# A change to a kernel

A Trainium2 kernel in raw Bass. Each change is traced through the code before it is run; then its result is given, and at the end why.

## The inputs

The reference program's inputs, by name, type and shape:

~~~text
x: float32 [8, 256, 1024]
itok_B_1_7: int32 [8]
itok_B_6_15: int32 [8]
L0_cond_weight: float32 [1024, 1024]
L0_cond_bias: float32 [1024]
L0_cond_lora_a_weights: float32 [8, 16, 1024]
L0_cond_lora_b_weights: float32 [8, 1024, 16]
L0_cond_scaling_factors: float32 [8]
L0_ffn_W_base: float32 [1024, 1024]
L0_ffn_b_base: float32 [1024]
L0_ffn_W_router: float32 [8, 1024]
L0_ffn_lora_A: float32 [8, 16, 1024]
L0_ffn_lora_B: float32 [8, 1024, 16]
L1_cond_base_weight: float32 [1024, 1024]
L1_cond_base_bias: float32 [1024]
L1_cond_lora_A_w: float32 [32, 16, 1024]
L1_cond_lora_B_w: float32 [32, 1024, 16]
L1_ffn_base_W: float32 [1024, 1024]
L1_ffn_router_W: float32 [8, 1024]
L1_ffn_lora_A: float32 [8, 1024, 16]
L1_ffn_lora_B: float32 [8, 16, 1024]
~~~

## The kernel

This version passes the check below. Parts that the changes do not touch are left out, as marked.

~~~python
from contextlib import ExitStack
import concourse.bass as bass
from concourse import mybir
LAYERS = 2
D = 1024
P = 128
KT = D // P
BATCH, SEQ = 8, 256
T = BATCH * SEQ
CH = 512
NCH = T // CH
BPC = CH // SEQ
TT = CH // P
R = 16
NE = 8
ER = NE * R
EXT = D + ER + NE
HX = ER + NE
NOB = -(-EXT // 512)
OBW = -(-EXT // (16 * NOB)) * 16
OB = tuple((o, min(OBW, EXT - o)) for o in range(0, EXT, OBW))
E_PITCH, HX_PITCH = (-(-n // 16) * 16 for n in (EXT, HX))
BIAS_PARTS = tuple((3 * P * i, 3 * P + (NE if i == NOB - 1 else 0)) for i in range(NOB))
RT = KT + 1
UNITS = RT * NOB
LOW = BPC * R
RHI = 2 * LOW
SROWS = RHI + 2 * NE
STACK = 3 * LOW
HALF = D // 2
KH = KT // 2
SUPER = NCH // 2
CHAIN = 13
W1, W2, W6, W5, W3, W7, W4 = range(7)
NM = 7
ORDER = tuple([(j, m) for j in (W1, W2, W6) for m in range(KH)]
              + [(j, m) for m2 in (0, 2) for j in (W5, W3) for m in (m2, m2 + 1)]
              + [(j, m) for j in (W7, W4) for m in range(KH)])
PLACE_OF = {jm: n for n, jm in enumerate(ORDER)}
B11, B21, B12, B22, T1, T2, T3, T4 = range(8)
SLOT_OF = ({B11: 0, T2: 0, T4: 0, B21: 1, T3: 1, B22: 2, B12: 3, T1: 3},
           {B11: 2, T2: 2, T4: 2, B21: 3, T3: 3, B22: 0, B12: 1, T1: 1})
READS = {W1: B11, W2: B21, W6: T2, W5: T1, W3: B22, W7: T3, W4: T4}
BEFORE = {B11: W3, B21: W5, B12: W7, B22: W4}
CHUNK_OF = {B11: (0, 0), B21: (0, 1), B12: (1, 0), B22: (1, 1)}
BANK_C11, BANK_U2, BANK_C12, BANK_C21, BANK_C22 = (0, 1, 2, 3), (4, 5, 0, 1), (2, 3, 4, 5), (0, 1, 2, 3), (4, 5, 0, 1)
S_BANK, H_BANK = 6, 7
SPLITS = (W1, W2, W4, W5, W6, W3, W7)
SUMS = (W5, W6, W3, W7)
E_ORDER = (0, 1, 4, 5, 6, 2, 3, 7)
def k_of(r):
    return r // 2 + KH * (r % 2)
def done_at(g, j, m):
    return NM * KH * g + PLACE_OF[j, m] + 1
def fused_layers(nc, xT, w0, ext, lb, a_tab, b_tab, scale_tab, ids, b0, b1, ident, smask, iota, rtail, out):
    f32, f32r = mybir.dt.float32, mybir.dt.float32r
    ALU = mybir.AluOpType
    ACT = mybir.ActivationFunctionType
    ds = bass.ds
    ctx = ExitStack()
    with ctx:
        sem_names = (
            "d_ids d_const d_w0h d_w1h d_w0a d_w0b d_lb d_adapt_a d_b d_scale d_b0 d_b1 d_bw "
            "w0h_hi w0h_lo w0_hi w0_lo ep_hi ep_lo e_hi e_lo lb_hi lb_lo acc_zero acc_half acc_done "
            "p_copied px_hi px_lo form_sum form_hi form_lo "
            "bw_hi bw_lo bwr_done bias_done bias_r_done stack_in stack_out pads_done warm_ones router_cols ones_done mul_done "
            "pe_unit pe_brow pe_bias pe_s pe_hx pe_h pe_logit pe_gate pe_m pe_out "
            "sx_done sxr_done low_hi low_lo h_done shi_done slo_done gap_done exp_done gate_done "
# ... lines 69 to 72 left out
        S = {n: ctx.enter_context(nc.semaphore(n)) for n in sem_names}
        d_w0 = [S["d_w0a"], S["d_w0b"]]
        d_e = [ctx.enter_context(nc.semaphore(f"d_e{k}")) for k in range(KT)]
        d_ep = [ctx.enter_context(nc.semaphore(f"d_ep{i}")) for i in range(2 * NOB)]
        d_xk = [ctx.enter_context(nc.semaphore(f"d_xk{i}")) for i in range(KT)]
        d_xb = [ctx.enter_context(nc.semaphore(f"d_xb{i}")) for i in range(4)]
        d_form = [ctx.enter_context(nc.semaphore(f"d_form{j}")) for j in range(NM)]
        d_ring = [ctx.enter_context(nc.semaphore(f"d_ring{i}")) for i in range(NM)]
        d_stack = [ctx.enter_context(nc.semaphore(f"d_stack{i}")) for i in range(2)]
        d_c11, d_c12, d_c21, d_c22 = ([ctx.enter_context(nc.semaphore(f"d_{n}{m}")) for m in range(KH)]
                                      for n in ("c11_", "c12_", "c21_", "c22_"))
        x_hi = [ctx.enter_context(nc.semaphore(f"x_hi{i}")) for i in range(8)]
        x_lo = [ctx.enter_context(nc.semaphore(f"x_lo{i}")) for i in range(8)]
        base = -(-nc.sbuf_base // 64) * 64
        at = [base]
        def place(name, shape, dt, offset=None):
            size = 4
            for n in shape[1:]:
                size *= n
            if offset is None:
                offset = at[0]
                at[0] += -(-size // 32) * 32
            return nc.alloc_sbuf_tensor_at(name, shape, dt, offset=offset)
# ... lines 96 to 103 left out
        E_TILE = 2 * E_PITCH * 4
# ... lines 105 to 119 left out
        px_hl = place("px_hl", [P, KT, 2, HX_PITCH], f32r)
        stack = [place(f"stack{i}", [P, D + ER], f32r) for i in range(2)]
        lb_at = at[0]
        lb_hl = place("lb_hl", [P, 2, D], f32r)
# ... lines 124 to 132 left out
        sx = place("sx", [SROWS, CH], f32)
        low_mv = [place(f"low_mv{i}", [P, CH], f32r) for i in range(2)]
        ident_sb = place("ident_sb", [P, P], f32)
        iota_sb = place("iota_sb", [P, TT, NE], f32)
# ... lines 137 to 158 left out
        ps = ctx.enter_context(nc.psum_tensor("ps", [P, 8, 512], f32))
        x1 = nc.dram_tensor("x1_scratch", (D, T), f32, kind="Internal").ap()
        bw_dram = nc.dram_tensor("bw_scratch", (LAYERS, P - 2 * LOW, 2, D + ER), f32, kind="Internal").ap()
        bwr_dram = nc.dram_tensor("bwr_scratch", (LAYERS, P - 2 * LOW, NE), f32, kind="Internal").ap()
        forms = nc.dram_tensor("form_scratch", (LAYERS, NM, P, KH, KH, 2 * P), f32, kind="Internal").ap()
        src_of, dst_of = (xT, x1), (x1, out)
        def fold_bank(r, ob):
            return (1 - r % 2) * NOB + ob
        def freed(nbytes):
            return (nbytes - 1) // E_TILE + 1
        def tokens_in(eng, g, block, k):
            l, s = g // SUPER, g % SUPER
            if s == 0 and block in (B11, B21):
                eng.wait_ge(d_xk[CHUNK_OF[block][1] * KH + k], 16 * (l + 1))
            else:
                eng.wait_ge(d_xb[block], 16 * (l + 1 if block in (B11, B21) else g + 1))
        RAW_TILE, SPLIT_TILE = CH * 4, 2 * CH * 4
        SLOTS_FROM = slot_at - x_at
        def raw_of(block, k):
            tb, half = CHUNK_OF[block]
            return x_raw[:, tb, half * KH + k, :]
        def plain(l, pair, j):
            half, cols = {W1: (0, slice(0, HALF)), W2: (1, slice(0, HALF)), W4: (1, slice(HALF, D))}[j]
            return p_raw[:, pair % 2, half, cols].rearrange("p (m n) -> p m n", m=KH)
        def by_tile(v):
            return v.rearrange("p (k b r) -> p k b r", k=KT, b=BATCH)
        def w0_starts(eng, l):
            eng.dma_start(w0_raw[:, 0, 1, 0:2 * P], w0[l, k_of(0), :, 0:2 * P]).then_inc(S["d_w0h"], 16)
            eng.dma_start(w0_raw[:, 1, 1, 0:2 * P], w0[l, k_of(1), :, 0:2 * P]).then_inc(S["d_w1h"], 16)
        block = ctx.enter_context(nc.Block())
        @block.sync
        def _(sp):
            def load_e(l, k):
                sp.dma_start(e_raw[:, k, 1, 0:EXT], ext[l, k * P:(k + 1) * P, :]).then_inc(d_e[k], 16)
            def load_first(l):
# ... lines 194 to 200 left out
                def pieces(i):
                    for ob, (o, n) in enumerate(OB):
                        k = E_ORDER[i]
                        sp.dma_start(e_raw[:, k, 1, o:o + n],
                                     ext[l, k * P:(k + 1) * P, o:o + n]).then_inc(d_ep[i * NOB + ob], 16)
# ... lines 206 to 216 left out
            def load_rest(l):
                if l:
                    g = SUPER * l - 1
                    for m in range(KH):
                        sp.wait_ge(d_c12[m], 16 * (g + 1))
                    sp.wait_ge(S["c22_done"], KH * (g + 1))
                load_e(l, 2)
                load_e(l, 3)
                if l:
                    sp.wait_ge(S["pe_m"], done_at(g, W4, KH - 1))
                load_e(l, 7)
            def load_const():
                sp.dma_start(ids_sb[:], ids).then_inc(S["d_ids"], 16)
                for dst, src in ((ident_sb, ident), (iota_sb, iota), (smask_sb, smask),
                                 (rlog[0], rtail), (rlog[1], rtail)):
                    sp.dma_start(dst[:], src).then_inc(S["d_const"], 16)
            def load_bias(l):
                sp.dma_start(b0_sb[:], b0[l]).then_inc(S["d_b0"], 16)
                sp.wait_ge(S["acc_zero"], l + 1)
                sp.dma_start(acc[0:1, :], b1[l]).then_inc(S["d_b1"], 16)
            def store_forms(l, pair, places):
                for i in places:
                    j = SPLITS[i]
                    sp.wait_ge(S["form_lo"], NM * (KH * l + pair) + i + 1)
                    sp.dma_start(forms[l, j, :, :, pair, :],
                                 f_hl[:, i, :, :, :].rearrange("p m h n -> p m (h n)").bitcast(f32)
                                 ).then_inc(d_form[j], 16)
# ... lines 244 to 264 left out
            def load_ring(l, s, n):
                j, m = ORDER[n]
                g = SUPER * l + s
                sp.wait_ge(d_form[j], 16 * KH * (l + 1))
                if s == 0 and n < NM:
                    sp.wait_ge(d_form[SPLITS[n]], 16 * KH * (l + 1))
                else:
                    sp.wait_ge(S["pe_m"], NM * KH * g + n - NM + 1)
                sp.dma_start(a_hl[:, n % NM, :, :, :].rearrange("p k h n -> p (k h n)").bitcast(f32),
                             forms[l, j, :, m, :, :].rearrange("p k n -> p (k n)")).then_inc(d_ring[n % NM], 16)
            def first_stack(l):
                tb, rows = 1, slice(LOW, 2 * LOW)
                for i, hl in enumerate((0, 1, 0)):
                    sp.dma_start(stack[tb][i * LOW:(i + 1) * LOW, :].bitcast(f32),
                                 bw_st[rows, hl, 0:D + ER].bitcast(f32)).then_inc(d_stack[tb], 16)
                sp.dma_start(rlog[tb][0:LOW, :], bwr[rows, :]).then_inc(d_stack[tb], 16)
            def load_stack(l, s, tb):
                rows = slice(tb * LOW, (tb + 1) * LOW)
                sp.wait_ge(S["d_bw"], 32 * (l + 1))
                sp.wait_ge(S["pe_out"], 16 * (SUPER * l + s - 1) + (12, 16)[tb])
                for i, hl in enumerate((0, 1, 0)):
                    sp.dma_start(stack[tb][i * LOW:(i + 1) * LOW, :].bitcast(f32),
                                 bw_dram[l, rows, hl, :]).then_inc(d_stack[tb], 16)
                sp.dma_start(rlog[tb][0:LOW, :], bwr_dram[l, rows, :]).then_inc(d_stack[tb], 16)
            def store(l, s, src, done, first, half, tb, ms):
                c = 2 * s + tb
                for m in ms:
                    sp.wait_ge(S["out_done"], 16 * (SUPER * l + s) + first + m + 1)
                    k = half * KH + m
                    sp.dma_start(dst_of[l][k * P:(k + 1) * P, c * CH:(c + 1) * CH], src(m)).then_inc(done[m], 16)
            def store_c11(l, s):
                store(l, s, lambda m: raw_of(B11, m), d_c11, 0, 0, 0, range(KH))
            def store_c12(l, s, ms):
                store(l, s, lambda m: raw_of(B12, m), d_c12, 4, 0, 1, ms)
            def store_c21(l, s):
                store(l, s, lambda m: c21[:, m, :], d_c21, 8, 1, 0, range(KH))
            def store_c22(l, s):
                store(l, s, lambda m: w57[:, m, :], d_c22, 12, 1, 1, range(KH))
# ... lines 303 to 377 left out
        def _(pe):
            def split_product(dst, w_hi, w_lo, m_hi, m_lo, start, stop, again=False):
                nc.tensor.matmul(dst, w_hi, m_hi, start=start, stop=False, skip_group_check=again)
                nc.tensor.matmul(dst, w_hi, m_lo, start=False, stop=False, skip_group_check=again)
                return nc.tensor.matmul(dst, w_lo, m_hi, start=False, stop=stop, skip_group_check=again)
            def fold_unit(r, k, ob, start, stop):
                o, n = OB[ob]
                w = [w0_hl[:, r % 2, hl, k * P:(k + 1) * P] for hl in range(2)]
                return split_product(ps[:, fold_bank(r, ob), 0:n], w[0], w[1],
                                     e_hl[:, k, 0, o:o + n], e_hl[:, k, 1, o:o + n], start, stop)
            def bias(l):
                pe.wait_ge(S["acc_done"], KT * (l + 1))
                pe.wait_ge(S["p_copied"], KT * NOB * (l + 1))
                pe.wait_ge(S["ones_done"], 1)
                bank = fold_bank(1, 0)
                for m in range(KT + 1):
                    nc.tensor.matmul(ps[:, bank, m:m + 1], acc[:, m * P:(m + 1) * P], ones_sb[:],
                                     start=True, stop=True)
                nc.tensor.matmul(ps[0:LOW + 1, bank, 2 * NE:3 * NE], pick_sb[:], acc[:, D + ER:EXT],
                                 start=True, stop=True).then_inc(S["pe_bias"], 1)
# ... lines 398 to 455 left out
            def logits(l, g, tb):
                u = 2 * g + tb
                pe.wait_ge(S["low_lo"], u + 1)
                pe.wait_ge(S["pads_done"], 4)
                if tb:
                    pe.wait_ge(d_stack[1], 64 * (g + 1))
# ... lines 462 to 465 left out
                pe.wait_ge(S["bias_r_done"], 2 * (l + 1))
                nc.tensor.matmul(ps[:, H_BANK, :], stack[tb][:, D:D + ER], low_mv[tb][:], start=False,
                                 stop=True).then_inc(S["pe_h"], 1)
                pe.wait_ge(S["sxr_done"], u + 1)
# ... lines 470 to 473 left out
            def transposes(g, tb):
                u = 2 * g + tb
                pe.wait_ge(S["h_done"], u + 1)
                pe.wait_ge(S["gate_done"], u + 1)
                for t in range(TT):
                    last = nc.tensor.transpose(ps[:, H_BANK, t * P:(t + 1) * P], gates[:, t, :], ident_sb[:])
                last.then_inc(S["pe_gate"], 1)
            def product(g, j, m, bank, start):
                n = PLACE_OF[j, m]
                block = READS[j]
                slot = SLOT_OF[g % SUPER][block]
                if m == 0:
                    pe.wait_ge(x_lo[block], KH * (g + 1))
                pe.wait_ge(d_ring[n % NM], 16 * (KH * g + n // NM + 1))
                for k in range(KH):
                    last = split_product(ps[:, bank, :], a_hl[:, n % NM, k, 0, :], a_hl[:, n % NM, k, 1, :],
                                         x_hl[:, slot, k, 0, :], x_hl[:, slot, k, 1, :],
                                         start and k == 0, k == KH - 1, not start)
                last.then_inc(S["pe_m"], 1)
            def low_and_experts(half, tb, m, bank, start=False):
                cols = slice((half * KH + m) * P, (half * KH + m + 1) * P)
                nc.tensor.matmul(ps[:, bank, :], stack[tb][:, cols], low_mv[tb][:], start=start, stop=False,
                                 skip_group_check=not start)
                split_product(ps[:, bank, :], lb_hl[:, 0, cols], lb_hl[:, 1, cols],
                              hg_hl[:, tb, 0, :], hg_hl[:, tb, 1, :], False, True, not start).then_inc(S["pe_out"], 1)
# ... lines 499 to 505 left out
                    def out_of(n):
                        return 16 * g + n
# ... lines 508 to 568 left out
        def _(act):
            def w0_split(l, buf, loads):
                act.wait_ge(d_w0[buf], loads)
                nc.scalar.copy(w0_hl[:, buf, 0, :], w0_raw[:, buf, 1, :]).then_inc(S["w0_hi"], 1)
            def e_split(l, k):
                act.wait_ge(d_e[k], 16 * (l + 1))
                nc.scalar.copy(e_hl[:, k, 0, 0:EXT], e_raw[:, k, 1, 0:EXT]).then_inc(S["e_hi"], 1)
            def first(l):
                def piece(i, ob):
                    k, (o, n) = E_ORDER[i], OB[ob]
                    act.wait_ge(d_ep[i * NOB + ob], 16 * (l + 1))
                    nc.scalar.copy(e_hl[:, k, 0, o:o + n], e_raw[:, k, 1, o:o + n]).then_inc(S["ep_hi"], 1)
                def start(r):
                    act.wait_ge(S[("d_w0h", "d_w1h")[r]], 16 * (l + 1))
                    nc.scalar.copy(w0_hl[:, r, 0, 0:2 * P], w0_raw[:, r, 1, 0:2 * P]).then_inc(S["w0h_hi"], 1)
                def rest_of(r):
                    act.wait_ge(d_w0[r], 16 * KH * l + 16)
                    nc.scalar.copy(w0_hl[:, r, 0, 2 * P:D], w0_raw[:, r, 1, 2 * P:D]).then_inc(S["w0_hi"], 1)
                if l:
                    piece(0, 0)
                    start(0)
                else:
                    start(0)
                    piece(0, 0)
                piece(0, 1)
                piece(0, 2)
                start(1)
                for ob in range(NOB):
                    piece(1, ob)
                rest_of(0)
                rest_of(1)
            def rest(l):
                for k in E_ORDER[2:]:
                    e_split(l, k)
            def p_evac(l, r):
                pair, half = r // 2, r % 2
                if half == 0 and pair >= 2:
                    act.wait_ge(S["form_lo"], NM * (KH * l + pair - 1))
                    act.wait_ge(S["form_sum"], len(SUMS) * (KH * l + pair - 1))
                    act.wait_ge(S["px_lo"], KT * l + r - 2)
                for ob, (o, n) in enumerate(OB):
                    act.wait_ge(S["pe_unit"], UNITS * l + r * NOB + ob + 1)
                    if ob == NOB - 1 and r + 2 < KT:
# ... lines 612 to 616 left out
            def form_split(l, pair):
                for i, j in enumerate(SPLITS):
                    if j in SUMS:
                        act.wait_ge(S["form_sum"], len(SUMS) * (KH * l + pair) + SUMS.index(j) + 1)
                        src = f_sum[:, i, :, 1, :]
                    else:
                        act.wait_ge(d_form[j], 16 * (KH * l + pair))
                        src = plain(l, pair, j)
                    nc.scalar.copy(f_hl[:, i, :, 0, :], src).then_inc(S["form_hi"], 1)
            def s_split(l, c):
                nc.scalar.copy(s_hl[:, :, 0:LOW].rearrange("p k (j r) -> p k j r", j=BPC),
                               a_raw[:, c * BPC:(c + 1) * BPC, :, :].rearrange("p j k r -> p k j r")
                               ).then_inc(S["shi_done"], 1)
# ... lines 630 to 645 left out
            def t1_split(g, ks):
                slot = SLOT_OF[g % SUPER][T1]
                for k in ks:
                    act.wait_ge(S["t1_done"], KH * g + k + 1)
                    nc.scalar.copy(x_hl[:, slot, k, 0, :], x_sum[:, slot, k, 1, :]).then_inc(x_hi[T1], 1)
            def t2_split(g):
                act.wait_ge(S["pe_m"], done_at(g, W1, KH - 1))
                for k in range(KH):
                    act.wait_ge(S["t2_done"], KH * g + k + 1)
                    nc.scalar.copy(x_hl[:, SLOT_OF[g % SUPER][T2], k, 0, :], c21[:, k, :]).then_inc(x_hi[T2], 1)
            def t3_split(g):
                act.wait_ge(S["pe_m"], done_at(g, W2, KH - 1))
                for k in range(KH):
                    act.wait_ge(S["t3_done"], KH * g + k + 1)
                    nc.scalar.copy(x_hl[:, SLOT_OF[g % SUPER][T3], k, 0, :], w57[:, k, :]).then_inc(x_hi[T3], 1)
            def t4_split(g):
                slot = SLOT_OF[g % SUPER][T4]
                for k in range(KH):
                    act.wait_ge(S["t4_done"], KH * g + k + 1)
                    nc.scalar.copy(x_hl[:, slot, k, 0, :], x_sum[:, slot, k, 1, :]).then_inc(x_hi[T4], 1)
            def adapters(l, g, tb, more):
                u = 2 * g + tb
                act.wait_ge(S["pe_s"], u + 1)
                nc.scalar.copy(sx[RHI:SROWS, :], ps[RHI:SROWS, S_BANK, :]).then_inc(S["sxr_done"], 1)
                act.wait_ge(S["sx_done"], u + 1)
                if g:
                    act.wait_ge(S["pe_out"], 16 * (g - 1) + (12, 16)[tb])
                for i in range(2):
                    ins = nc.scalar.copy(low_mv[tb][i * LOW:(i + 1) * LOW, :], sx[0:LOW, :])
                ins.then_inc(S["low_hi"], 1)
                if more:
                    s_split(l, 2 * (g % SUPER) + tb + 1)
            def first_stack(l):
                act.wait_ge(S["bw_lo"], NOB * (l + 1))
                act.wait_ge(S["bwr_done"], l + 1)
                if l:
                    act.wait_ge(S["pe_logit"], NCH * l)
                    act.wait_ge(S["pe_out"], 16 * SUPER * l)
                nc.scalar.copy(rlog[0][0:LOW, :], bwr[0:LOW, :])
                for cols, done in ((slice(D, D + ER), "stack_in"), (slice(0, D), "stack_out")):
                    for i, hl in enumerate((0, 1, 0)):
                        ins = nc.scalar.copy(stack[0][i * LOW:(i + 1) * LOW, cols], bw_st[0:LOW, hl, cols].bitcast(f32))
                    ins.then_inc(S[done], 1)
            def inner(g, tb):
                act.wait_ge(S["pe_h"], 2 * g + tb + 1)
                if g + tb:
                    act.wait_ge(S["hg_done"], 2 * g + tb)
                nc.scalar.copy(h_sb[:], ps[:, H_BANK, :]).then_inc(S["h_done"], 1)
            def top_exp(g, tb):
                act.wait_ge(S["gap_done"], 2 * g + tb + 1)
                nc.scalar.activation(ex[:], gap[:], ACT.Exp).then_inc(S["exp_done"], 1)
            def hg_split(g, tb):
                act.wait_ge(S["hg_done"], 2 * g + tb + 1)
                if g:
                    act.wait_ge(S["pe_out"], 16 * (g - 1) + (12, 16)[tb])
                nc.scalar.copy(hg_hl[:, tb, 0, :], hg[:]).then_inc(S["hg_hi"], 1)
            def keep_w1(l, g, m):
                act.wait_ge(S["pe_m"], done_at(g, W1, m))
                if g % SUPER == 0:
                    act.wait_ge(S["d_bw"], 32 * (l + 1))
                    act.wait_ge(S["stack_out"], l + 1)
                    act.wait_ge(d_stack[1], 64 * (g + 1))
                if g:
                    act.wait_ge(S["r22_done"], KH * (g - 1) + m + 1)
                nc.scalar.copy(u2[:, m, :], ps[:, BANK_C11[m], :]).then_inc(S["w1_done"], 1)
            def keep_w5(g, m):
                act.wait_ge(S["pe_m"], done_at(g, W5, m))
                act.wait_ge(x_lo[T3], KH * g + m + 1)
                nc.scalar.copy(w57[:, m, :], ps[:, BANK_C12[m], :]).then_inc(S["w5_done"], 1)
# ... lines 715 to 717 left out
            for l in range(LAYERS):
# ... lines 719 to 744 left out
                act.wait_ge(S["form_sum"], len(SUMS) * (KH * l + KH - 1))
                for ob, (o, n) in enumerate(OB):
                    act.wait_ge(S["pe_unit"], UNITS * l + KT * NOB + ob + 1)
                    nc.scalar.copy(bw_st[:, 0, o:o + n], ps[:, fold_bank(KT, ob), 0:n]).then_inc(S["bw_hi"], 1)
# ... lines 749 to 772 left out
                    t1_split(g, range(2))
                    inner(g, 1)
                    t1_split(g, range(2, 3))
                    top_exp(g, 1)
                    t1_split(g, range(3, 4))
                    hg_split(g, 1)
                    for m in range(2):
                        keep_w5(g, m)
                    t4_split(g)
                    for m in range(2, KH):
                        keep_w5(g, m)
                    if more:
                        x_split(l, g + 1, B11)
                        x_split(l, g + 1, B21)
                    elif l + 1 < LAYERS:
                        first(l + 1)
                        rest(l + 1)
        @block.vector
        def _(dve):
            def sub(dst, a, b):
                return nc.vector.tensor_tensor(dst, a, b, ALU.subtract)
            def add(dst, a, b):
                return nc.vector.tensor_tensor(dst, a, b, ALU.add)
            def w0_split(l, i, buf):
                dve.wait_ge(S["w0_hi"], RT * l + i + 1)
                sub(w0_hl[:, buf, 1, :], w0_raw[:, buf, 1, :],
                    w0_hl[:, buf, 0, :].bitcast(f32)).then_inc(S["w0_lo"], 1)
            def e_split(l, i):
                k = E_ORDER[i]
                dve.wait_ge(S["e_hi"], (KT - 2) * l + i - 1)
                sub(e_hl[:, k, 1, 0:EXT], e_raw[:, k, 1, 0:EXT], e_hl[:, k, 0, 0:EXT].bitcast(f32)).then_inc(S["e_lo"], 1)
            def first(l):
                def piece(i, ob):
                    k, (o, n) = E_ORDER[i], OB[ob]
                    dve.wait_ge(S["ep_hi"], 2 * NOB * l + i * NOB + ob + 1)
                    sub(e_hl[:, k, 1, o:o + n], e_raw[:, k, 1, o:o + n],
                        e_hl[:, k, 0, o:o + n].bitcast(f32)).then_inc(S["ep_lo"], 1)
                def start(r):
                    dve.wait_ge(S["w0h_hi"], 2 * l + r + 1)
                    sub(w0_hl[:, r, 1, 0:2 * P], w0_raw[:, r, 1, 0:2 * P],
                        w0_hl[:, r, 0, 0:2 * P].bitcast(f32)).then_inc(S["w0h_lo"], 1)
                def rest_of(r):
                    dve.wait_ge(S["w0_hi"], RT * l + r + 1)
                    sub(w0_hl[:, r, 1, 2 * P:D], w0_raw[:, r, 1, 2 * P:D],
                        w0_hl[:, r, 0, 2 * P:D].bitcast(f32)).then_inc(S["w0_lo"], 1)
                if l:
                    piece(0, 0)
                    start(0)
                else:
                    start(0)
                    piece(0, 0)
                piece(0, 1)
                piece(0, 2)
                start(1)
                for ob in range(NOB):
                    piece(1, ob)
                rest_of(0)
                rest_of(1)
            def rest(l):
                for i in range(2, KT):
                    e_split(l, i)
            def acc_row(l, k):
                for hl in range(2):
                    if hl:
                        dve.wait_ge(S["acc_half"], KT * l + k + 1)
                    elif k + l:
                        dve.wait_ge(S["acc_done"], KT * l + k)
                    ins = nc.vector.scalar_tensor_tensor(acc[:], e_hl[:, k, hl, 0:EXT].bitcast(f32), b0_sb[:, k:k + 1],
                                                         acc[:], op0=ALU.mult, op1=ALU.add)
                    ins.then_inc(S["acc_done" if hl else "acc_half"], 1)
            def px_split(l, r):
                dve.wait_ge(S["px_hi"], KT * l + r + 1)
                sub(px_hl[:, k_of(r), 1, 0:HX], p_raw[:, r // 2 % 2, r % 2, D:EXT],
                    px_hl[:, k_of(r), 0, 0:HX].bitcast(f32)).then_inc(S["px_lo"], 1)
            def form_split(l, pair):
                for i, j in enumerate(SPLITS):
                    dve.wait_ge(S["form_hi"], NM * (KH * l + pair) + i + 1)
                    if j in SUMS:
                        if j in (W5, W6):
                            dve.wait_ge(S["form_sum"], len(SUMS) * (KH * l + pair) + {W5: 2, W6: 3}[j])
                        src = f_sum[:, i, :, 1, :]
                    else:
                        src = plain(l, pair, j)
                    sub(f_hl[:, i, :, 1, :], src, f_hl[:, i, :, 0, :].bitcast(f32)).then_inc(S["form_lo"], 1)
            def s_split(l, c):
                dve.wait_ge(S["shi_done"], NCH * l + c + 1)
                v = [s_hl[:, :, hl * LOW:(hl + 1) * LOW].rearrange("p k (j r) -> p k j r", j=BPC) for hl in range(2)]
                sub(v[1], a_raw[:, c * BPC:(c + 1) * BPC, :, :].rearrange("p j k r -> p k j r"),
                    v[0].bitcast(f32)).then_inc(S["slo_done"], 1)
            def x_split(g, block, ks=range(KH)):
                slot = SLOT_OF[g % SUPER][block]
                for k in ks:
                    dve.wait_ge(x_hi[block], KH * g + k + 1)
                    sub(x_hl[:, slot, k, 1, :], raw_of(block, k),
                        x_hl[:, slot, k, 0, :].bitcast(f32)).then_inc(x_lo[block], 1)
            def sum_split(g, block, raw):
                slot = SLOT_OF[g % SUPER][block]
                for k in range(KH):
                    dve.wait_ge(x_hi[block], KH * g + k + 1)
                    sub(x_hl[:, slot, k, 1, :], raw[:, k, :],
                        x_hl[:, slot, k, 0, :].bitcast(f32)).then_inc(x_lo[block], 1)
            def made_split(g, block, ks=range(KH)):
                slot = SLOT_OF[g % SUPER][block]
                for k in ks:
                    dve.wait_ge(x_hi[block], KH * g + k + 1)
                    sub(x_hl[:, slot, k, 1, :], x_sum[:, slot, k, 1, :],
                        x_hl[:, slot, k, 0, :].bitcast(f32)).then_inc(x_lo[block], 1)
            count = [0]
            def chain(ins, wait=True):
                ins.then_inc(S["dve_step"], 1)
                count[0] += 1
                if wait:
                    dve.wait_ge(S["dve_step"], count[0])
            def adapters(l, g, tb, more):
                u, c = 2 * g + tb, 2 * (g % SUPER) + tb
                dve.wait_ge(S["pe_s"], u + 1)
                halves = [slice(j * SEQ, (j + 1) * SEQ) for j in range(BPC)]
                for j, half in enumerate(halves):
                    b = c * BPC + j
                    ins = nc.vector.tensor_scalar(low_b[:, half], ps[LOW:2 * LOW, S_BANK, half],
                                                  mul_sb[LOW:2 * LOW, b:b + 1], None, ALU.mult)
                chain(ins)
                for j, half in enumerate(halves):
                    b = c * BPC + j
                    ins = nc.vector.scalar_tensor_tensor(sx[0:LOW, half], ps[0:LOW, S_BANK, half],
                                                         mul_sb[0:LOW, b:b + 1], low_b[:, half],
                                                         op0=ALU.mult, op1=ALU.add)
                ins.then_inc(S["sx_done"], 1)
                dve.wait_ge(S["low_hi"], u + 1)
                sub(low_mv[tb][2 * LOW:STACK, :], sx[0:LOW, :],
                    low_mv[tb][0:LOW, :].bitcast(f32)).then_inc(S["low_lo"], 1)
                if more:
                    s_split(l, c + 1)
            def routing(g, tb):
                u = 2 * g + tb
                dve.wait_ge(S["pe_logit"], u + 1)
                chain(nc.vector.tensor_copy(lg[:].rearrange("p t e -> p (t e)"), ps[:, S_BANK, 0:TT * NE]))
                nc.vector.memset(gap[:], 0.0)
                for t in range(TT):
                    ins = nc.vector.max(top[:, t, :], lg[:, t, :])
                chain(ins)
                sub(gap[:], top[:, :, 1:2], top[:, :, 0:1]).then_inc(S["gap_done"], 1)
                for t in range(TT):
                    ins = nc.vector.max_index(top_i[:, t, :], top[:, t, :], lg[:, t, :])
                chain(ins)
                chain(nc.vector.tensor_copy(top_f[:], top_i[:]))
                chain(nc.vector.tensor_tensor(ma[:], iota_sb[:], top_f[:, :, 0:1].broadcast_to([P, TT, NE]),
                                              ALU.is_equal), False)
                chain(nc.vector.tensor_tensor(mb[:], iota_sb[:], top_f[:, :, 1:2].broadcast_to([P, TT, NE]),
                                              ALU.is_equal), False)
                dve.wait_ge(S["exp_done"], u + 1)
                chain(nc.vector.tensor_scalar(den[:], ex[:], 1.0, None, ALU.add))
                chain(nc.vector.reciprocal(wb[:], den[:]))
                chain(nc.vector.tensor_scalar(wa[:], wb[:], 2.0, None, ALU.mult))
                chain(nc.vector.tensor_tensor(den[:], ex[:], wa[:], ALU.mult))
                chain(nc.vector.tensor_tensor(ma[:], ma[:], wa[:].broadcast_to([P, TT, NE]), ALU.mult), False)
                chain(nc.vector.tensor_tensor(mb[:], mb[:], den[:].broadcast_to([P, TT, NE]), ALU.mult))
                nc.vector.tensor_tensor(gates[:].rearrange("p t (e r) -> p (t e) r", r=R),
                                        *(m[:].rearrange("p t e -> p (t e)").unsqueeze(2)
                                          .broadcast_to([P, TT * NE, R]) for m in (ma, mb)),
                                        ALU.add).then_inc(S["gate_done"], 1)
            def gated(g, tb):
                u = 2 * g + tb
                dve.wait_ge(S["h_done"], u + 1)
                dve.wait_ge(S["pe_gate"], u + 1)
                nc.vector.scalar_tensor_tensor(hg[:], h_sb[:], bias_sb[:, KT:KT + 1], ps[:, H_BANK, :],
                                               op0=ALU.add, op1=ALU.mult).then_inc(S["hg_done"], 1)
                dve.wait_ge(S["hg_hi"], u + 1)
                sub(hg_hl[:, tb, 1, :], hg[:], hg_hl[:, tb, 0, :].bitcast(f32)).then_inc(S["hg_lo"], 1)
            def result(dst, bank, k, rest_of_sum):
                return nc.vector.scalar_tensor_tensor(dst, ps[:, bank, :], bias_sb[:, k:k + 1], rest_of_sum,
                                                      op0=ALU.add, op1=ALU.add)
            def out_c11(g, m):
                dve.wait_ge(S["pe_out"], 16 * g + m + 1)
                result(raw_of(B11, m), BANK_C11[m], m, raw_of(B11, m)).then_inc(S["out_done"], 1)
            def keep_u2(g, m):
                dve.wait_ge(S["pe_m"], done_at(g, W6, m))
                dve.wait_ge(S["w1_done"], KH * g + m + 1)
                add(u2[:, m, :], ps[:, BANK_U2[m], :], u2[:, m, :]).then_inc(S["u2_done"], 1)
            def out_c12(g, m):
                dve.wait_ge(S["pe_out"], 16 * g + 4 + m + 1)
                dve.wait_ge(S["r12_done"], KH * g + m + 1)
                result(raw_of(B12, m), BANK_C12[m], m, raw_of(B12, m)).then_inc(S["out_done"], 1)
            def keep_w57(g, m):
                dve.wait_ge(S["pe_m"], done_at(g, W7, m))
                dve.wait_ge(S["w5_done"], KH * g + m + 1)
                add(w57[:, m, :], ps[:, BANK_C21[m], :], w57[:, m, :]).then_inc(S["w57_done"], 1)
            def out_c21(g, m):
                dve.wait_ge(S["pe_out"], 16 * g + 8 + m + 1)
                dve.wait_ge(S["r21_done"], KH * g + m + 1)
                result(c21[:, m, :], BANK_C21[m], KH + m, c21[:, m, :]).then_inc(S["out_done"], 1)
            def out_c22(g, m):
                dve.wait_ge(S["pe_out"], 16 * g + 12 + m + 1)
                dve.wait_ge(S["c22_done"], KH * g + m + 1)
                result(w57[:, m, :], BANK_C22[m], KH + m, w57[:, m, :]).then_inc(S["out_done"], 1)
            nc.vector.memset(hg_hl[:, 0, 0, :].bitcast(f32), 1.0).then_inc(S["warm_ones"], 1)
            nc.vector.memset(ones_sb[:], 1.0)
            nc.vector.memset(sx[:], 1.0)
            nc.vector.memset(pick_sb[:, 0:LOW], 0.0)
            nc.vector.memset(pick_sb[:, LOW:LOW + 1], 1.0).then_inc(S["ones_done"], 1)
            for pad in (stack[0], stack[1], low_mv[0], low_mv[1]):
                nc.vector.memset(pad[STACK:P, :].bitcast(f32), 0.0).then_inc(S["pads_done"], 1)
            first(0)
            rest(0)
            for l in range(LAYERS):
                dve.wait_ge(S["d_b0"], 16 * (l + 1))
                dve.wait_ge(S["d_b1"], 16 * (l + 1))
                dve.wait_ge(S["e_lo"], (KT - 2) * (l + 1))
                dve.wait_ge(S["ep_lo"], 2 * NOB * (l + 1))
                for r in range(KT):
                    if r % 2 == 0:
                        acc_row(l, r)
                    px_split(l, r)
                    if r + 2 < KT:
                        w0_split(l, r + 2, r % 2)
                    elif r + 2 == KT:
                        dve.wait_ge(S["w0_hi"], RT * (l + 1))
                        sub(by_tile(w0_hl[:, 0, 1, :]), b_raw[:].rearrange("p b k r -> p k b r"),
                            by_tile(w0_hl[:, 0, 0, :]).bitcast(f32)).then_inc(S["w0_lo"], 1)
                    if r % 2 == 0:
                        acc_row(l, r + 1)
                    if r % 2:
                        form_split(l, r // 2)
                    if r == 5:
                        s_split(l, 0)
                        dve.wait_ge(S["d_const"], 80)
                        dve.wait_ge(S["d_scale"], 16 * BATCH * (l + 1))
                        for j in range(BPC):
                            last = nc.vector.tensor_scalar(
                                mul_sb[:].rearrange("p (c j) -> p c j", j=BPC)[:, :, j],
                                scale_sb[:].rearrange("p (c j) -> p c j", j=BPC)[:, :, j],
                                smask_sb[:, j:j + 1], None, ALU.mult)
                        last.then_inc(S["mul_done"], 1)
                dve.wait_ge(S["px_lo"], KT * (l + 1))
                nc.vector.tensor_copy(s_hl[:, :, RHI:SROWS].rearrange("p k (h e) -> p k h e", h=2),
                                      px_hl[:, :, :, ER:HX]).then_inc(S["router_cols"], 1)
                g = SUPER * l
                x_split(g, B11)
                x_split(g, B21)
                dve.wait_ge(S["pe_bias"], l + 1)
                if l:
                    dve.wait_ge(S["pe_logit"], NCH * l)
                nc.vector.tensor_copy(bias_sb[:], ps[:, fold_bank(1, 0), 0:KT + 1]).then_inc(S["bias_done"], 1)
                dve.wait_ge(S["d_const"], 80)
                for tb in range(2):
                    nc.vector.tensor_copy(rlog[tb][LOW:LOW + 1, :], ps[LOW:LOW + 1, fold_bank(1, 0), 2 * NE:3 * NE]
                                          ).then_inc(S["bias_r_done"], 1)
                for ob, (o, n) in enumerate(OB):
                    dve.wait_ge(S["bw_hi"], NOB * l + ob + 1)
                    sub(bw_st[:, 1, o:o + n], ps[:, fold_bank(KT, ob), 0:n],
                        bw_st[:, 0, o:o + n].bitcast(f32)).then_inc(S["bw_lo"], 1)
                n = OB[-1][1]
                nc.vector.tensor_copy(bwr[:], ps[:, fold_bank(KT, NOB - 1), n - NE:n]).then_inc(S["bwr_done"], 1)
                dve.wait_ge(S["mul_done"], l + 1)
                for s in range(SUPER):
                    g = SUPER * l + s
                    more = s + 1 < SUPER
                    adapters(l, g, 0, True)
                    if s:
                        x_split(g, B12)
                    else:
                        dve.wait_ge(S["lb_hi"], l + 1)
                        sub(lb_hl[:, 1, :], lb_raw[:, 1, :], lb_hl[:, 0, :].bitcast(f32)).then_inc(S["lb_lo"], 1)
                    routing(g, 0)
                    if s == 0:
                        x_split(g, B12)
                    gated(g, 0)
                    x_split(g, B22)
                    sum_split(g, T2, c21)
                    for m in range(KH):
                        out_c11(g, m)
                    sum_split(g, T3, w57)
                    adapters(l, g, 1, more)
                    made_split(g, T1, range(2))
                    routing(g, 1)
                    made_split(g, T1, range(2, 4))
                    for m in range(KH):
                        keep_u2(g, m)
                    gated(g, 1)
                    made_split(g, T4)
                    for m in range(KH):
                        out_c12(g, m)
                    if more:
                        x_split(g + 1, B11)
                    keep_w57(g, 0)
                    keep_w57(g, 1)
                    if more:
                        x_split(g + 1, B21, range(2))
                    keep_w57(g, 2)
                    keep_w57(g, 3)
                    if more:
                        x_split(g + 1, B21, range(2, KH))
                    elif l + 1 < LAYERS:
                        first(l + 1)
                    for m in range(KH):
                        out_c21(g, m)
                    for m in range(KH):
                        out_c22(g, m)
                    if not more and l + 1 < LAYERS:
                        rest(l + 1)
        @block.gpsimd
        def _(pool):
            def form_sums(l, pair):
                left, right = slice(0, HALF), slice(HALF, D)
                a11, a21 = (p_raw[:, pair % 2, 0, cols].rearrange("p (m n) -> p m n", m=KH) for cols in (left, right))
                a12, a22 = (p_raw[:, pair % 2, 1, cols].rearrange("p (m n) -> p m n", m=KH) for cols in (left, right))
                s1, s2, s4, s3 = (f_sum[:, SPLITS.index(j), :, 1, :] for j in SUMS)
                count = len(SUMS) * (KH * l + pair)
                pool.wait_ge(S["p_copied"], KT * NOB * l + (2 * pair + 2) * NOB)
                if l:
                    pool.wait_ge(S["pe_m"], NM * KH * SUPER * l)
                pool.wait_ge(d_form[W5], 16 * (KH * l + pair))
                nc.gpsimd.tensor_tensor(s1, a21, a22, ALU.add).then_inc(S["form_sum"], 1)
                pool.wait_ge(d_form[W6], 16 * (KH * l + pair))
                pool.wait_ge(S["form_sum"], count + 1)
                nc.gpsimd.tensor_tensor(s2, s1, a11, ALU.subtract).then_inc(S["form_sum"], 1)
                pool.wait_ge(d_form[W3], 16 * (KH * l + pair))
                pool.wait_ge(S["form_sum"], count + 2)
                nc.gpsimd.tensor_tensor(s4, a12, s2, ALU.subtract).then_inc(S["form_sum"], 1)
                pool.wait_ge(d_form[W7], 16 * (KH * l + pair))
                nc.gpsimd.tensor_tensor(s3, a11, a21, ALU.subtract).then_inc(S["form_sum"], 1)
            def make_t3(l, g, k):
                tokens_in(pool, g, B12, k)
                tokens_in(pool, g, B22, k)
                if g % SUPER:
                    pool.wait_ge(d_c22[k], 16 * g)
                else:
                    pool.wait_ge(S["d_bw"], 32 * (l + 1))
                    pool.wait_ge(S["stack_out"], l + 1)
                    pool.wait_ge(d_stack[1], 64 * (g + 1))
                    pool.wait_ge(S["form_lo"], NM * KH * (l + 1))
                    pool.wait_ge(S["px_lo"], KT * (l + 1))
                nc.gpsimd.tensor_tensor(w57[:, k, :], raw_of(B22, k), raw_of(B12, k),
                                        ALU.subtract).then_inc(S["t3_done"], 1)
            def make_t2(l, g, k):
                tokens_in(pool, g, B11, k)
                pool.wait_ge(S["t3_done"], KH * g + k + 1)
                if g % SUPER:
                    pool.wait_ge(d_c21[k], 16 * g)
                else:
                    pool.wait_ge(S["pe_bias"], l + 1)
                nc.gpsimd.tensor_tensor(c21[:, k, :], w57[:, k, :], raw_of(B11, k),
                                        ALU.add).then_inc(S["t2_done"], 1)
            def make_t1(g, k):
                pool.wait_ge(S["t2_done"], KH * g + k + 1)
                pool.wait_ge(S["pe_hx"], 2 * g + 2)
                nc.gpsimd.tensor_tensor(x_sum[:, SLOT_OF[g % SUPER][T1], k, 1, :], raw_of(B22, k), c21[:, k, :],
                                        ALU.subtract).then_inc(S["t1_done"], 1)
            def make_t4(g, k):
                pool.wait_ge(S["t2_done"], KH * g + k + 1)
                pool.wait_ge(S["pe_m"], done_at(g, W6, KH - 1))
                nc.gpsimd.tensor_tensor(x_sum[:, SLOT_OF[g % SUPER][T4], k, 1, :], raw_of(B21, k), c21[:, k, :],
                                        ALU.subtract).then_inc(S["t4_done"], 1)
            def add_12(g, m):
                pool.wait_ge(S["u2_done"], KH * g + m + 1)
                pool.wait_ge(x_lo[B12], KH * g + m + 1)
                nc.gpsimd.tensor_tensor(raw_of(B12, m), raw_of(B12, m), u2[:, m, :],
                                        ALU.add).then_inc(S["r12_done"], 1)
            def add_21(g, m):
                pool.wait_ge(S["u2_done"], KH * g + m + 1)
                pool.wait_ge(S["t1_done"], KH * g + m + 1)
                pool.wait_ge(S["t4_done"], KH * g + m + 1)
                pool.wait_ge(x_lo[T2], KH * g + m + 1)
                nc.gpsimd.tensor_tensor(c21[:, m, :], raw_of(B21, m), u2[:, m, :],
                                        ALU.add).then_inc(S["r21_done"], 1)
            def add_22(g, m):
                pool.wait_ge(S["t1_done"], KH * g + m + 1)
                pool.wait_ge(S["u2_done"], KH * g + m + 1)
                pool.wait_ge(x_lo[B22], KH * g + m + 1)
                nc.gpsimd.tensor_tensor(raw_of(B22, m), raw_of(B22, m), u2[:, m, :],
                                        ALU.add).then_inc(S["r22_done"], 1)
            def make_c22(g, m):
                pool.wait_ge(S["r22_done"], KH * g + m + 1)
                pool.wait_ge(S["w57_done"], KH * g + m + 1)
                nc.gpsimd.tensor_tensor(w57[:, m, :], w57[:, m, :], raw_of(B22, m),
                                        ALU.add).then_inc(S["c22_done"], 1)
            for l in range(LAYERS):
                if l:
                    for m in range(KH):
                        pool.wait_ge(d_c21[m], 16 * SUPER * l)
                nc.gpsimd.memset(acc[:], 0.0).then_inc(S["acc_zero"], 1)
                pool.wait_ge(S["e_lo"], (KT - 2) * (l + 1))
                if l == 0:
                    pool.wait_ge(S["d_ids"], 16)
                else:
                    pool.wait_ge(S["slo_done"], NCH * l)
                    pool.wait_ge(S["pe_out"], 16 * SUPER * l)
                first, count = ((0, 8), (8, 32))[l]
                a_l, b_l, s_l = (tab[first:first + count] for tab in (a_tab, b_tab, scale_tab))
                def gather(batches):
                    for b in batches:
                        who = pool.value_load(ids_sb[0:1, BATCH * l + b:BATCH * l + b + 1], min_val=0, max_val=count - 1)
                        for dst, tab, done in ((a_raw, a_l, "d_adapt_a"), (b_raw, b_l, "d_b")):
                            pool.dma_start(dst[:, b:b + 1, :, :].rearrange("p o k r -> p (o k r)"),
                                           tab[ds(who, 1)].rearrange("o p n -> (o p) n")).then_inc(S[done], 16)
                        pool.dma_start(scale_sb[:, b:b + 1],
                                       s_l[ds(who, 1)].broadcast_to([2 * LOW, 1])).then_inc(S["d_scale"], 16)
                gather(range(4))
                form_sums(l, 0)
                gather(range(4, BATCH))
                for pair in range(1, KH):
                    form_sums(l, pair)
                for k in range(KH):
                    make_t3(l, SUPER * l, k)
                for k in range(KH):
                    make_t2(l, SUPER * l, k)
                for s in range(SUPER):
                    g = SUPER * l + s
                    for k in range(KH):
                        make_t1(g, k)
                    for m in range(KH):
                        add_12(g, m)
                    for k in range(KH):
                        make_t4(g, k)
                    for m in range(KH):
                        add_21(g, m)
                    for m in range(KH):
                        add_22(g, m)
                    for m in range(KH):
                        make_c22(g, m)
                    if s + 1 < SUPER:
                        for k in range(KH):
                            make_t3(l, g + 1, k)
                        for k in range(KH):
                            make_t2(l, g + 1, k)
def kernel(**inputs):
    import numpy as np
    import concourse.bacc as bacc
    from concourse.bass_utils import run_bass_kernel_spmd
    a = {k: np.asarray(v) for k, v in inputs.items()}
    smask = (np.arange(2 * LOW)[:, None] % LOW // R == np.arange(BPC)).astype(np.float32)
    rtail = np.zeros((SROWS, NE), np.float32)
    rtail[RHI:RHI + NE] = rtail[RHI + NE:] = np.eye(NE)
    def tiles(w):
        return w.reshape(KT, P, KT, P).transpose(2, 1, 0, 3).reshape(KT, P, D)
    def per_adapter(w):
        return w.reshape(-1, KT, P, R).transpose(0, 2, 1, 3).reshape(-1, P, KT * R)
    def extended(w, la, wr):
        return np.concatenate([w.T, la, wr.T], 1)
    arrays = {
        "xT": a["x"].reshape(T, D).T,
        "w0": np.stack([tiles(a["L0_cond_weight"]), tiles(a["L1_cond_base_weight"])]),
        "ext": np.stack([
            extended(a["L0_ffn_W_base"], a["L0_ffn_lora_A"].reshape(ER, D).T, a["L0_ffn_W_router"]),
            extended(a["L1_ffn_base_W"], a["L1_ffn_lora_A"].transpose(1, 0, 2).reshape(D, ER), a["L1_ffn_router_W"]),
        ]),
        "lb": np.stack([a["L0_ffn_lora_B"].transpose(0, 2, 1).reshape(ER, D), a["L1_ffn_lora_B"].reshape(ER, D)]),
        "a_tab": np.concatenate([per_adapter(a["L0_cond_lora_a_weights"].transpose(0, 2, 1)),
                                 per_adapter(a["L1_cond_lora_A_w"].transpose(0, 2, 1))]),
        "b_tab": np.concatenate([per_adapter(a["L0_cond_lora_b_weights"]), per_adapter(a["L1_cond_lora_B_w"])]),
        "scale_tab": np.concatenate([a["L0_cond_scaling_factors"], np.ones(32, np.float32)])[:, None],
        "ids": np.concatenate([a["itok_B_1_7"], a["itok_B_6_15"]])[None],
        "b0": np.stack([a["L0_cond_bias"], a["L1_cond_base_bias"]]).reshape(LAYERS, KT, P).transpose(0, 2, 1),
        "b1": np.stack([np.concatenate([a["L0_ffn_b_base"], np.zeros(EXT - D, np.float32)]),
                        np.zeros(EXT, np.float32)])[:, None],
        "ident": np.eye(P, dtype=np.float32),
        "smask": smask,
        "iota": np.broadcast_to(np.arange(NE, dtype=np.float32), (P, TT, NE)),
        "rtail": rtail,
    }
    arrays = {f"in_{k}": np.ascontiguousarray(v) for k, v in arrays.items()}
    nc = bacc.Bacc("TRN2", target_bir_lowering=False, num_devices=1)
    args = {k[3:]: nc.dram_tensor(k, v.shape, mybir.dt.from_np(v.dtype), kind="ExternalInput").ap()
            for k, v in arrays.items()}
    args["out"] = nc.dram_tensor("out_T", (D, T), mybir.dt.float32, kind="ExternalOutput").ap()
    fused_layers(nc, **args)
    r = run_bass_kernel_spmd(nc, [arrays], core_ids=[0])
    return r.results[0]["out_T"].T.reshape(BATCH, SEQ, D)
~~~

## The check

Each version is built for the chip and then run in the instruction-level simulator with its race detector on. The run must end, and the outputs must be finite and agree with the reference within bounds. A version can fail by a data race, a semaphore race, a deadlock, NaN or inf, wrong values, a read of memory that it has not written, or a refusal by the build. The simulator fills memory that was never written with NaN and refuses most reads of bytes that still belong to an earlier tile.

## Change 1, to the kernel above

~~~diff
--- before.py
+++ after.py
@@ -970,8 +970,6 @@
             nc.vector.memset(sx[:], 1.0)
             nc.vector.memset(pick_sb[:, 0:LOW], 0.0)
             nc.vector.memset(pick_sb[:, LOW:LOW + 1], 1.0).then_inc(S["ones_done"], 1)
-            for pad in (stack[0], stack[1], low_mv[0], low_mv[1]):
-                nc.vector.memset(pad[STACK:P, :].bitcast(f32), 0.0).then_inc(S["pads_done"], 1)
             first(0)
             rest(0)
             for l in range(LAYERS):
@@ -1151,6 +1149,14 @@
                     for m in range(KH):
                         pool.wait_ge(d_c21[m], 16 * SUPER * l)
                 nc.gpsimd.memset(acc[:], 0.0).then_inc(S["acc_zero"], 1)
+                if l == 0:
+                    pool.wait_ge(S["acc_zero"], 1)
+                    for i, pad in enumerate((stack[0][STACK:P, :], stack[1][STACK:P, :],
+                                             low_mv[0][STACK:P, :], low_mv[1][STACK:P, :])):
+                        if i:
+                            pool.wait_ge(S["pads_done"], i)
+                        nc.gpsimd.memset(pad.bitcast(f32), 0.0).then_inc(S["pads_done"], 1)
+                    pool.wait_ge(S["pads_done"], 4)
                 pool.wait_ge(S["e_lo"], (KT - 2) * (l + 1))
                 if l == 0:
                     pool.wait_ge(S["d_ids"], 16)
~~~

### Trace

1. Hunk by hunk.
   - Vector stream, start: four memsets of partitions `STACK:P` of `stack[0]`, `stack[1]`, `low_mv[0]` and `low_mv[1]` are removed, each with a `pads_done` increment. No wait goes with them.
   - Gpsimd stream, after `memset(acc[:], 0.0)`, only for `l == 0`: a wait on `acc_zero` for 1, four memsets of the same regions with the same increment, waits on `pads_done` for 1, 2 and 3 between them, and a wait for 4 at the end.

2. Shapes and operands. BPC = 512/256 = 2, so LOW = 32, STACK = 96 and the pads are partitions 96 to 127. `stack[i]` is [128, 1152] and `low_mv[i]` is [128, 512]; both come from `place`, so they are in SBUF. The Trainium skill (GPSIMD Engine Reference) lists `memset` among that engine's operations and denies it only PSUM. The bytes are seen as f32 by the same bitcast as before. The slice is now taken in the tuple, and `pad.bitcast(f32)` works on the same access pattern. The operands are legal.

3. Are the same bytes covered? The old loop wrote `pad[STACK:P, :]` for four tensors; the new tuple names the same four with full columns. No pad is left at NaN.

4. Can Pool block itself? Trip l = 0: the acc memset raises `acc_zero` to 1, and the wait for 1 is met. i = 0: no wait, `pads_done` goes to 1. i = 1 waits for 1, then 2. i = 2 waits for 2, then 3. i = 3 waits for 3, then 4. The last wait for 4 is met. Every one of these waits is fed by an earlier instruction on the same queue, which needs nothing else. For l = 1 the block is not emitted, so the count stays at 4.

5. Can different increments meet the `pads_done` waits? After the removal Pool is its only printed incrementer. Each increment is issued after a wait on the previous one, so each value has one meaning. The reader `pe.wait_ge(S["pads_done"], 4)` needs all four increments. For `acc_zero`, the second increment, in layer 1, comes after Pool has passed its wait for 1. SP's `wait_ge(S["acc_zero"], l + 1)` is unchanged.

6. Who reads the pads, and after what? In `logits`, PE waits for `low_lo` and `pads_done` 4, and only then reads `stack[tb][:, D:D + ER]` with `low_mv[tb][:]` over all 128 partitions. Since 4 comes only after all four memsets complete, both tensors are covered for tb = 0 and tb = 1. `low_and_experts` reads `stack[tb][:, cols]` and `low_mv[tb][:]`. Its bank results need the adapters and `hg_hl`, and `hg` comes through `pe_h`, which `logits` increments after that wait. Part of `logits` and the unit order in the PE body are left out; the printed wait stands at the head of `logits`.

7. Do other writers touch partitions 96 to 127? ACT's `first_stack` writes `i * LOW:(i + 1) * LOW` for i = 0, 1, 2, hence rows 0 to 95. The DMAs of `first_stack` and `load_stack` use the same rows. In `low_mv`, ACT writes rows 0 to 63 and the vector engine writes 64 to 95. All of these are disjoint from the pads, so a later pad memset cannot erase them. An alias would need an explicit offset; only `lb_at`, which begins after both stacks, is printed there.

8. Did `pads_done` also carry an order for other Vector memsets? `ones_done` still follows `memset(sx[:], 1.0)`, `ones_sb` and both `pick_sb` writes, and `bias` waits for it. `sx` is rewritten by ACT and the vector engine only after `pe_s`. Before that, PE needs `w0_lo`-style Vector results for the fold and `s_hl` parts behind `router_cols`, all later on the strict-FIFO Vector queue. The question was whether PE lost its view of the `sx` fill. It did not: `ones_done` and these later increments remain. `hg_hl`'s `warm_ones` is untouched.

9. Pool neighbours. The acc memset and the pad memsets write disjoint tensors and read nothing. The skill's warning is that consecutive Pool instructions do not synchronise the eight cores when one reads another core's partitions; no pad memset reads SBUF, and explicit waits separate them anyway. Next comes the `e_lo` wait, fed by the vector engine's `rest(0)`, which does not wait on Pool. SP's acc row load needs only `acc_zero`. The gathers start slightly later at most, with their own semaphores.

10. Weighing. No fault was found. The riskiest new access is PE's first full-height read of `stack[0]` and `low_mv[0]`, now filled by another engine; `pe.wait_ge(S["pads_done"], 4)` closes it. What remains is the unseen placement and PE order. The forecast is that this version passes.

Verdict before the run: it passes the check (chance of passing: 94 in 100).

### Result

The version passed the check. It also gave the right result on a Trainium2 chip.

## Why change 1 passed

A near version failed with a data race:

~~~text
RaceCondition: Serialization hazard (Pool instruction with Q7 core 0 writing SBUF partitions 96-111 then Pool instruction with Q7 core 6 writing SBUF partitions 96-111): the earlier instruction is Pool instruction #9 and engine Pool is only synchronized with Pool instructions through #8 when the current instruction issues; two Q7 cores both reading, or both writing, the same 16 SBUF partitions at the same time can corrupt data and hang the Pool engine (seen on trn2 hardware). Make the Pool engine wait for the earlier instruction's completion before it issues the current one.
Earlier instruction:
[cut]
~~~

From that version to this one:

~~~diff
--- before.py
+++ after.py
@@ -1157,4 +1157,5 @@
                             pool.wait_ge(S["pads_done"], i)
                         nc.gpsimd.memset(pad.bitcast(f32), 0.0).then_inc(S["pads_done"], 1)
+                    pool.wait_ge(S["pads_done"], 4)
                 pool.wait_ge(S["e_lo"], (KT - 2) * (l + 1))
                 if l == 0:
~~~

A Pool memset that starts at partition 96 has its Q7 cores counted from there, so core 0 writes partitions 96-111 of `low_mv[1]`. A Pool instruction over 128 partitions from partition 0 puts core 6 on the same 96-111. Disjoint tensors do not help: the hazard goes by core and partition group. The rule comes from the message; the quoted GPSIMD page warns only of reading what another core wrote.

The weakest place is the edge after the last pad memset. The next Pool compute in program order is the first add of `form_sums(l, 0)`, likely the second instruction in the message. Its printed waits, `p_copied` and `d_form[W5]` (for 0 at that point), and the earlier `e_lo` and `d_ids`, do not depend on the fourth memset; PE waits for `pads_done` in `logits`, which `p_copied` has no printed need of. The line `pool.wait_ge(S["pads_done"], 4)` gives that order, and it is the only line that differs in the near version. The message's "only synchronized with Pool instructions through #8", with #9 as the earlier instruction, fits the last memset left unwaited.

The edge before the pads is the mirror case: core 6 of the acc memset, then core 0 of the first pad. `pool.wait_ge(S["acc_zero"], 1)` closes it. No run without that wait is shown here.

The trace in hindsight. The forecast was right, but the trace missed the main risk. Step 4 lists the wait for 4 only as one that cannot block.

Step 9 sets aside the ordering on "disjoint tensors" and "no pad memset reads SBUF". Both are true, but neither settles it: two cores writing partitions 96-111 suffices. It adds "explicit waits separate them anyway", which covers the edges up to the last pad, and never reaches the `form_sums` add that follows.

Step 10 is false in "The riskiest new access is PE's first full-height read": the near version fails on Pool against Pool, closed by the final Pool wait.

Steps 6, 7 and 8 rest partly on left-out PE order and placement; the pass settles those doubts for the simulator, and the chip run gave the right result.

To carry over. When a memset starting at a partition other than 0 moves onto Pool, count each Q7 core's partitions from the operand's start and check that Pool waits for completion before and after it, next to compute instructions with another start, even on different tensors.
